# A change to a kernel

A Trainium2 kernel in raw Bass. Each change is traced through the code before it is run; then its result is given, and at the end why.

## The inputs

From the reference program:

~~~python
kernel_name = 'mk_flamingo_gated_d1_seqx_r4_e9f7d0'
~~~

The reference program's inputs, by name, type and shape:

~~~text
x: float32 [4, 512, 256]
ctx_1024: float32 [4, 512, 256]
mask_Bx1xSxS2_ik1: int32 [4, 1, 512, 512]
g_xattn: float32 [1]
g_ffn: float32 [1]
L0_xattn_adj: float32 [512, 512]
L0_xattn_Wq: float32 [256, 256]
L0_xattn_bq: float32 [256]
L0_xattn_Wk: float32 [256, 256]
L0_xattn_bk: float32 [256]
L0_xattn_Wv: float32 [256, 256]
L0_xattn_bv: float32 [256]
L0_xattn_Wo: float32 [256, 256]
L0_xattn_bo: float32 [256]
L0_ffn_gate_w: float32 [8, 256]
L0_ffn_w1: float32 [8, 256, 1024]
L0_ffn_b1: float32 [8, 1024]
L0_ffn_w2: float32 [8, 1024, 256]
L0_ffn_b2: float32 [8, 256]
~~~

## The kernel

This version passes the check below. Parts that the changes do not touch are left out, as marked.

~~~python
from contextlib import ExitStack
import concourse.bass as bass
from concourse import mybir
ALU = mybir.AluOpType
ACT = mybir.ActivationFunctionType
AX = mybir.AxisListType
F32 = mybir.dt.float32
BF16 = mybir.dt.bfloat16
I32 = mybir.dt.int32
ds = bass.ds
P = 128
EPS = 1e-5
SHUT = 1e28
BIG = 3e38
K_PARTS = (3, 3, 2)
PAIRS = sum(K_PARTS)
def build(nc, x, ctx_in, mask, g_xattn, g_ffn, adj, Wq, bq, Wk, bk, Wv, bv, Wo, bo,
          gate_w, w1, b1, w2, b2, out):
    B, S, E = x.shape
    X, _, DFF = w1.shape
    D = P // PAIRS
    H = E // D
    QT = S // P
    EC = E // P
# ... lines 25 to 37 left out
    NG = H // HG
# ... lines 39 to 45 left out
    assert (D, H, E, S) == (16, 16, 256, 512)
# ... lines 47 to 71 left out
    TAIL_A = [(15, "heads", 0), (18, "heads", 1), (23, "turn", 0), (25, "turn", 1), (29, "out", 0),
              (33, "out", 1), (38, "normed", 0), (41, "normed", 1), (43, "gate", (0, 1)), (51, "rank", 0)]
# ... lines 74 to 79 left out
    LAST_USES = sorted([(10, "values", 0), (11, "values", 1), (13, "heads", 0), (14, "heads", 1), (16, "turn", 0),
                        (18, "turn", 1), (20, "out", 0), (22, "out", 1), (27, "normed", 0), (29, "normed", 1),
                        (31, "gate", (0, 1)), (39, "rank", 0), (45, "heads", 2), (46, "heads", 3), (48, "turn", 2),
# ... lines 83 to 113 left out
    with ExitStack() as st:
        def sb(name, shape, dt=F32):
            return st.enter_context(nc.sbuf_tensor(name, shape, dt))
        def sem(name):
            return st.enter_context(nc.semaphore(name))
        w2s = sb("w2s", [P, X, FC, E])
        stack = w2s[:].rearrange("p x c e -> p (x c e)").bitcast(BF16).rearrange(
            "p (b t h s) -> p b t h s", b=2, t=2, h=H)
# ... lines 122 to 127 left out
        vals = sb("vals", [P, QT, H, VW])
# ... lines 129 to 135 left out
        xT = sb("xT", [P, EC, S])
# ... lines 137 to 141 left out
        ident = sb("ident", [P, P])
# ... lines 143 to 154 left out
        tg = sb("tg", [P, 2])
# ... lines 156 to 166 left out
        xgT = xT[:].rearrange("p k (u t) -> p u k t", u=4)[:, 0:2]
        orow = cT[:, 0].rearrange("p (u e) -> p u e", u=2)
        eout = cT[:].rearrange("p k s -> p (k s)").rearrange("p (u e) -> p u e", u=EOUT)
        spare = parts[:].rearrange("p t m a s -> p (t m a s)").bitcast(F32)
        ew1 = [adjr[:].rearrange("p t s -> p (t s)").rearrange("p (k f) -> p k f", k=EC),
               spare[:, 0:EC * DFF].rearrange("p (k f) -> p k f", k=EC), w1s[:, 2], w1s[:, 3]]
        erow = [(spare[:, EC * DFF + 2 * E * u:EC * DFF + 2 * E * u + E],
                 spare[:, EC * DFF + 2 * E * u + E:EC * DFF + 2 * E * (u + 1)]) for u in range(2)]
        erow.append((xT[:, 0, S - E:S], xT[:, 1, S - E:S]))
        ytmp = cT[:, 1].rearrange("p (u e) -> p u e", u=2)
        rinv = sb("rinv", [P, 2, H])
        st2 = sb("st2", [P, 2, 6])
        mv2 = sb("mv2", [P, 2, 2])
        rstd2 = sb("rstd2", [P, 2])
        ids = sb("ids", [P, B + 1, QT], I32)
        pair = sb("pair", [P, QT, 2], I32)
        posi = sb("posi", [P, QT], I32)
        empty = sb("empty", [P, TOK * X // P, 2], I32)
        slots = sb("slots", [P, SLOTS_R, 2], I32)
        eid = sb("eid", [P, SLOTS_R], I32)
        base_i = sb("base_i", [P, SLOTS_R], I32)
        gidx = sb("gidx", [P, 2], I32)
        eidx = sb("eidx", [P, EARLY], I32)
        least, done, stepd = (sb(n, [P, X]) for n in ("least", "done", "stepd"))
        xidx = sb("xidx", [P, 2], I32)
        sidx = sb("sidx", [P, 2], I32)
        ltri = sb("ltri", [P, P], BF16)
        ones = sb("ones", [P, P], BF16)
        onehot = sb("onehot", [P, QT, X], BF16)
        seven = sb("seven", [P, X])
        region = sb("region", [P, X])
        region0 = sb("region0", [P, X])
        thr = sb("thr", [P, NT])
        slotn = sb("slotn", [P, SLOTS_R])
        live = sb("live", [P, B + 1])
        dead = sb("dead", [P, B + 1])
        iot = sb("iot", [P, SLOTS_R], I32)
        key, place = (sb(n, [P, QT, X]) for n in ("key", "place"))
        mx, sm, em, km, wt, posf = (sb(n, [P, QT]) for n in ("mx", "sm", "em", "km", "wt", "posf"))
        cnt, tiles, end, end2, span = (sb(n, [P, X]) for n in ("cnt", "tiles", "end", "end2", "span"))
        cmp_t = sb("cmp_t", [P, X, NT])
        cmp_s = sb("cmp_s", [P, SLOTS_R, X])
        ef, bf = sb("ef", [P, SLOTS_R]), sb("bf", [P, SLOTS_R])
        bank = [st.enter_context(nc.psum_tensor(f"bank{i}", [P, 512], F32)) for i in range(8)]
        sc_bank, tr_bank, pv_bank, sp_bank = bank[0:NS], bank[NS:NS + NTB], bank[5], bank[6:8]
        part_d = nc.dram_tensor("part_d", [2, 2, 3, H, D, S], BF16, kind="Internal").ap()
        x1_d = nc.dram_tensor("x1_d", [TOK + 1, E], F32, kind="Internal").ap()
        xn_d = nc.dram_tensor("xn_d", [TOK + 1, E], F32, kind="Internal").ap()
        slot_d = nc.dram_tensor("slot_d", [X * TOK + P, 2], I32, kind="Internal").ap()
        x_v = x.rearrange("b (t p) e -> b p t e", p=P)
        c_v = ctx_in.rearrange("b (t p) e -> b p t e", p=P)
        m_v = mask.rearrange("b o (t p) s -> b p (o t) s", p=P)
        adj_v = adj.rearrange("(t p) s -> p t s", p=P)
        xt_v = x.rearrange("b (t p) e -> (b t) p e", p=P)
        out_v = out.rearrange("b s e -> (b s) e")
        w1_v = w1.rearrange("x (k p) f -> x p k f", p=P)
        (s_small, s_gatew, s_bcast, s_x, s_ctx, s_mask, s_const, s_m, s_stat, s_mv, s_rstd,
         s_xn, s_p0, s_rest, s_p1, s_parts, s_stack, s_adjm, s_penal, s_v, s_score,
         s_xT, s_masked, s_shact, s_shpool, s_trans, s_cact, s_abs, s_pv, s_osb, s_tg, s_vinit, s_first) = [
            sem(n) for n in (
                "small", "gatew", "bcast", "x", "ctx", "mask", "const", "m", "stat", "mv",
                "rstd", "xn", "p0", "rest", "p1", "parts", "stack", "adjm", "penal", "v",
                "score", "xT", "masked", "shact", "shpool", "trans", "cact", "abs", "pv", "osb", "tg", "vinit", "first")]
        s_wraw = [sem(f"wraw{w}") for w in range(4)]
        s_waited = [sem("waited0"), sem("waited1")]
        s_partd, t_x, t_out = ([sem(f"{n}{k}") for k in range(2)] for n in ("partd", "t_xres", "t_out"))
        s_adj = sem("adj")
        r_fill, f_free = sem("r_fill"), sem("f_free")
        s_eps, t_eps, s_half = sem("eps"), sem("t_eps"), sem("half")
        s_md = [sem("md0"), sem("md1")]
        (t_rinv, t_attn, t_atT, t_x1, t_stat, t_mv, t_rstd, t_row, t_x2T, t_rowfree, r_dve, t_ones) = [
            sem("t_" + n) for n in (
                "rinv", "attn", "atT", "x1", "stat", "mv", "rstd", "row", "x2T", "rowfree", "r_dve", "ones")]
        (r_exp, r_sub, r_oh, r_pair, r_scat, r_free, r_ids, r_init, r_eid, r_w2,
         r_b2, r_mx, r_st, r_wt) = [sem("r_" + n) for n in (
             "exp", "sub", "oh", "pair", "scat", "free", "ids", "init", "eid",
             "w2", "b2", "mx", "st", "wt")]
        r_slots = [sem("r_slots0"), sem("r_slots1")]
        (f_xt, f_xgT, f_h, f_hT, f_y, f_tmp, f_out, f_gi, f_xi, f_si) = [
            sem("f_" + n) for n in ("xt", "xgT", "h", "hT", "y", "tmp", "out", "gi", "xi", "si")]
        e_dve, e_eid, e_slots, e_idx = (sem("e_" + n) for n in ("dve", "eid", "slots", "idx"))
        e_w1 = [sem(f"e_w1{u}") for u in range(len(ew1))]
        e_row, e_x1 = ([sem(f"e_{n}{u}") for u in range(EROWS)] for n in ("row", "x1"))
        e_sc = [sem(f"e_sc{u}") for u in range(EOUT)]
        f_w1 = [sem("f_w1_0"), sem("f_w1_1")]
        f_row = [sem("f_row0"), sem("f_row1")]
        f_x1 = [sem("f_x1_0"), sem("f_x1_1")]
        f_sc = [sem("f_sc0"), sem("f_sc1")]
        def xg_bank(u):
            return bank[0][:, u * E:(u + 1) * E]
        def h_bank(u, c):
            return bank[1 + 2 * u + c // 4][:, (c % 4) * P:(c % 4 + 1) * P]
        def y_bank(u):
            return bank[5 + u][:, 0:E]
        def early_y_bank(s):
            return y_bank(0 if s == 1 else s % 2)
        block = st.enter_context(nc.Block())
        def wait_apart(eng, s, value):
            eng.wait_ge(s, value)
            eng.sem_inc(s_waited[eng is nc.vector], 1)
        STACKED = 16 * 2 * PAIRS
        PARTED = 16 * EC
        def tile_of(n):
            g, r = divmod(n % TILES, TPG)
            qh, hg = divmod(g, NG)
            q2, j = divmod(r, HG)
            return g, qh * QPG + q2, q2, hg * HG + j, j
        @block.sync
        def _(sp):
            def load_w(n):
                sp.dma_start(wraw[:, n], (Wq, Wk, Wv, Wo)[n].rearrange("(m p) e -> p m e", p=P)
                             ).then_inc(s_wraw[n], 16)
            sp.dma_start(xin[:], x_v[0]).then_inc(s_x, 16)
            load_w(0)
            sp.dma_start(cin[:], c_v[0]).then_inc(s_ctx, 16)
            load_w(1)
            sp.dma_start(rowsm[0:X * FC, :], b1.rearrange("x (c p) -> (x c) p", p=P)).then_inc(s_small, 16)
            sp.dma_start(rowsm[X * FC:X * FC + EC, :], bq.rearrange("(c p) -> c p", p=P)).then_inc(s_small, 16)
            sp.dma_start(rowsm[X * FC + EC:X * FC + 2 * EC, :], bk.rearrange("(c p) -> c p", p=P)).then_inc(s_small, 16)
            sp.dma_start(maski[:], m_v[0]).then_inc(s_mask, 16)
            sp.dma_start(adjr[:], adj_v).then_inc(s_adj, 16)
            load_w(2)
            load_w(3)
            sp.dma_start(gate_r, gate_w).then_inc(s_gatew, 16)
            for dst, src in ((bvb[:], bv), (bob[:], bo)):
                sp.dma_start(dst, src.rearrange("(o e) -> o e", o=1).to_broadcast([P, E])).then_inc(s_bcast, 16)
            for n, g in enumerate((g_xattn, g_ffn)):
                sp.dma_start(gr[:, n:n + 1], g.rearrange("(o e) -> o e", o=1).to_broadcast([P, 1])).then_inc(s_bcast, 16)
            def part_out(b, par, m, t):
                sp.wait_ge(s_parts, b * 4 + (2 * m + t + 1))
                sp.dma_start(part_d[par, t, :, m * (H // EC):(m + 1) * (H // EC)].rearrange(
                    "o a h d s -> (o h d) a s"), parts[:, t, m]).then_inc(s_partd[t], 16)
            def stack_in(par, t, h0, h1, done):
                rank = 0
                for q_part, n in enumerate(K_PARTS):
                    for k_part in range(n):
                        src = part_d[par, t, (q_part, k_part)[t], h0:h1].rearrange("o h d s -> (o d) h s")
                        sp.dma_start(stack[rank:P:PAIRS, par, t, h0:h1].rearrange(
                            "p o h s -> p (o h) s"), src).then_inc(done, 16)
                        rank += 1
            sp.wait_ge(s_xT, 2)
            sp.dma_start(xin[:], x_v[1]).then_inc(s_x, 16)
            sp.wait_ge(s_xT, 4)
            sp.dma_start(cin[:], c_v[1]).then_inc(s_ctx, 16)
            for m in range(EC):
                for t in range(2):
                    part_out(0, ds(0, 1), m, t)
                for t in range(2):
                    sp.wait_ge(s_partd[t], 16 * (m + 1))
                    stack_in(ds(0, 1), t, m * H // EC, (m + 1) * H // EC, (s_first, s_stack)[m])
            def load_xres(t, u):
                sp.dma_start(xres[:, u], xt_v[ds(t, 1)].rearrange("b p e -> p (b e)")).then_inc(t_x[u], 16)
            def rows_out(b, t, k):
                u = k % 2
                sp.wait_ge(t_row, b * 4 + k + 1)
                sp.dma_start(x1_d[ds((t + u) * P, P), :], rows[:, u, 0:E]).then_inc(t_out[u], 16)
                sp.dma_start(xn_d[ds((t + u) * P, P), :], rows[:, u, E:2 * E]).then_inc(t_out[u], 16)
            def next_xres(b, nxt, k):
                sp.wait_ge(t_x1, b * 4 + k + 1)
                if nxt is not None:
                    load_xres(nxt + k % 2, k % 2)
            def rows_free(b, k):
                for u in range(2):
                    sp.wait_ge(t_out[u], b * 64 + (16 * k + 32))
                    sp.wait_ge(t_x2T, b * 4 + k + u + 1)
                    sp.sem_inc(t_rowfree, 1)
            def tail_pair(b, t, k, nxt):
                for u in range(2):
                    next_xres(b, nxt, k + u)
                for u in range(2):
                    rows_out(b, t, k + u)
                rows_free(b, k)
            def load_x(b):
                sp.wait_ge(s_xT, (b - 1) * 4 + 2)
                sp.dma_start(xin[:], x_v[ds(b, 1)].rearrange("b p t e -> p (b t) e")).then_inc(s_x, 16)
            def load_ctx(b):
                sp.wait_ge(s_xT, (b - 1) * 4 + 4)
                sp.dma_start(cin[:], c_v[ds(b, 1)].rearrange("b p t e -> p (b t) e")).then_inc(s_ctx, 16)
            for u in range(2):
                load_xres(NT - 2 + u, u)
            for b in range(B - 1):
                t, par = b * QT, ds((b + 1) % 2, 1)
                sp.wait_ge(s_adjm, b * QT + QT)
                sp.dma_start(maski[:], m_v[ds(b + 1, 1)].rearrange("b p t e -> p (b t) e")).then_inc(s_mask, 16)
                if b + 2 < B:
                    load_x(b + 2)
                    load_ctx(b + 2)
                part_out(b + 1, par, 0, 0)
                next_xres(b, t, 0)
                part_out(b + 1, par, 0, 1)
                next_xres(b, t, 1)
                part_out(b + 1, par, 1, 0)
                rows_out(b, (t + (NT - 2)) % NT, 0)
                rows_out(b, (t + (NT - 2)) % NT, 1)
                part_out(b + 1, par, 1, 1)
                for side in range(2):
                    sp.wait_ge(s_partd[side], (b + 1) * PARTED + PARTED)
                    stack_in(par, side, 0, H, s_stack)
                rows_free(b, 0)
                tail_pair(b, t, 2, t + 2)
            def load_w2(e):
                sp.dma_start(w2s[:, e], w2[e].rearrange("(c p) f -> p c f", p=P)).then_inc(r_w2, 16)
            last = B - 1
            tail_pair(last, last * QT - 2, 0, last * QT)
            sp.wait_ge(s_score, last * TILES)
            for e in range(X // 2):
                load_w2(e)
            sp.wait_ge(s_adjm, B * QT)
            sp.dma_start(b2b, b2.rearrange("(o x) e -> o (x e)", o=1).to_broadcast([P, X * E]).rearrange(
                "p (x e) -> p x e", x=X)).then_inc(r_b2, 16)
            def early_w1(s):
                u = s % len(ew1)
                e = sp.value_load(eid[0:1, s:s + 1], min_val=0, max_val=X - 1)
                sp.dma_start(ew1[u], w1_v[ds(e, 1)].rearrange("x p k f -> p (x k) f")).then_inc(e_w1[u], 16)
            sp.wait_ge(s_parts, B * 4)
            for t in range(2):
                sp.wait_ge(s_partd[t], B * PARTED)
            sp.wait_ge(e_eid, 1)
            for s in range(2):
                early_w1(s)
            sp.wait_ge(s_score, last * TILES + 3 * TILES // 4)
            for e in range(X // 2, X, 2):
                load_w2(e)
            sp.wait_ge(r_scat, B * (16 * QT))
            for s in range(EARLY):
                at = sp.value_load(base_i[0:1, s:s + 1], min_val=0, max_val=X * TOK)
                sp.dma_start(slots[:, s], slot_d[ds(at, P), :]).then_inc(e_slots, 16)
            tail_pair(last, last * QT, 2, last * QT + 2)
            sp.wait_ge(s_score, B * TILES)
            for e in range(X // 2 + 1, X, 2):
                load_w2(e)
            sp.wait_ge(s_pv, B * GROUPS)
            for s in range(2, 4):
                early_w1(s)
            sp.wait_ge(f_h, FC)
            early_w1(4)
            rows_out(B, NT - 2, 0)
            rows_out(B, NT - 2, 1)
            rows_free(B, 0)
            def load_slots(j, v, after=None):
                at = sp.value_load(base_i[0:1, ds(j + EARLY, 1)], min_val=0, max_val=X * TOK)
                if after is not None:
                    sp.wait_ge(f_xt, after + EARLY)
                sp.dma_start(slots[:, ds(j + EARLY, 1), :].rearrange("p s a -> p (s a)"),
                             slot_d[ds(at, P), :]).then_inc(r_slots[v], 16)
            def load_w1(j, v, after=None):
                e = sp.value_load(eid[0:1, ds(j + EARLY, 1)], min_val=0, max_val=X - 1)
                if after is not None:
                    sp.wait_ge(f_h, FC * (after + EARLY))
                sp.dma_start(w1s[:, v], w1_v[ds(e, 1)].rearrange("x p k f -> p (x k) f")).then_inc(f_w1[v], 16)
            sp.wait_ge(r_eid, 1)
            for v in range(2):
                load_w1(v, v)
            sp.wait_ge(r_scat, (B + 1) * (16 * QT))
            for v in range(2):
# ... lines 422 to 431 left out
        def _(po):
            po.memset(ident[:], 0.0).then_inc(s_const, 1)
            po.memset(ones[:], 1.0).then_inc(s_const, 1)
# ... lines 435 to 437 left out
            po.affine_select(out=ident[:], in_=ident[:], compare_op=ALU.not_equal, fill=1.0, base=0,
                             pattern=[[-1, P]], channel_multiplier=1).then_inc(s_const, 1)
            po.memset(vals[:], 0.0).then_inc(s_vinit, 1)
# ... lines 441 to 447 left out
            po.wait_ge(s_vinit, 1)
            po.memset(vals[:, :, :, D:D + 1], 1.0).then_inc(s_vinit, 1)
            po.affine_select(out=ltri[:], in_=ones[:], compare_op=ALU.is_gt, fill=0.0, base=0,
# ... lines 451 to 502 left out
            def pairs(b):
                po.tensor_copy(pair[:, :, 0], ids[:, ds(b, 1), :].rearrange("p b t -> p (b t)")).then_inc(r_ids, 1)
# ... lines 505 to 535 left out
            def step(b, n, last=False):
                if (n < TILES or not last) and n % 8 not in ACT_SHIFTS:
                    m = n % TILES % NB
                    wait_apart(po, s_masked, b * TILES + n + 1)
                    po.tensor_scalar(prob[:, m], prob[:, m], -1.0, negmax[:, m:m + 1], ALU.mult, ALU.add
                                     ).then_inc(s_shpool, 1)
# ... lines 542 to 559 left out
                if n in MASK_STEPS:
                    qt = MASK_STEPS[n]
                    if qt % 2 == 0:
                        wait_apart(po, s_masked, b * TILES + (qt // 2 + 1) * (TILES // 2))
# ... lines 564 to 592 left out
            def gather_normed(j, i, v):
                wait_apart(po, r_slots[v], i * 16 + 16)
                po.tensor_copy(gidx[:, v:v + 1], slots[:, ds(j + EARLY, 1), 0]).then_inc(f_gi, 1)
                wait_apart(po, f_gi, j + 1)
                po.indirect_dma_start(rows[:, v, E:2 * E], None, xn_d,
                                      bass.IndirectOffsetOnAxis(ap=gidx[:, v:v + 1], axis=0)
                                      ).then_inc(f_row[v], 16)
            def gather_x(j, i, v):
                po.tensor_copy(xidx[:, v:v + 1], slots[:, ds(j + EARLY, 1), 0]).then_inc(f_xi, 1)
                wait_apart(po, f_xi, j + 1)
                po.indirect_dma_start(rows[:, v, 0:E], None, x1_d,
                                      bass.IndirectOffsetOnAxis(ap=xidx[:, v:v + 1], axis=0)
                                      ).then_inc(f_x1[v], 16)
            def scatter_index(j, v):
                po.tensor_copy(sidx[:, v:v + 1], slots[:, ds(j + EARLY, 1), 0]).then_inc(f_si, 1)
            def scatter(j, v):
                wait_apart(po, f_si, j + 1)
                po.indirect_dma_start(out_v, bass.IndirectOffsetOnAxis(ap=sidx[:, v:v + 1], axis=0),
                                      orow[:, v], None, bounds_check=TOK - 1,
                                      oob_is_err=False).then_inc(f_sc[v], 16)
            def scattered(i, v):
                po.wait_ge(f_sc[v], i * 16 + 16)
                po.sem_inc(f_free, 1)
            for v in range(2):
                gather_normed(v, 0, v)
            for v in range(2):
                gather_x(v, 0, v)
            early_scatter(4)
            def hand_on(j, i, v, gi, first=False, more=True):
                if more:
                    wait_apart(po, f_xt, j + (EARLY + 1))
                    gather_normed(j + 2, gi, v)
                scatter_index(j, v)
                if not first:
                    scattered(i, 1 - v)
                wait_apart(po, f_out, j + (EARLY + 1))
                if more:
                    gather_x(j + 2, gi, v)
                scatter(j, v)
            hand_on(0, 0, 0, 1, first=True)
            with po.Fori(0, LATE // 2 - 2) as i:
                hand_on(i * 2 + 1, i, 1, i + 1)
                hand_on(i * 2 + 2, i, 0, i + 2)
            hand_on(LATE - 3, (LATE - 4) // 2, 1, LATE // 2 - 1)
            for j in range(LATE - 2, LATE):
                hand_on(j, (j - 1) // 2, j % 2, None, more=False)
        @block.tensor
        def _(pe):
            def bank_free(b, i):
                k = PRE + i
                if b > 0 or k >= 2:
                    pe.wait_ge(s_md[k % 2], free(b, i))
                return sp_bank[k % 2]
            pe.wait_ge(s_const, 3)
            def turn_w(w, i):
                pe.wait_ge(s_wraw[w], 16)
                o = bank_free(0, i)
                for k in range(EC):
                    for m in range(EC):
# ... lines 652 to 658 stand in the diff
            pe.transpose(bank_free(0, setup_at("small"))[:, 0:nr], rowsm, ident[0:nr, 0:nr]).then_inc(s_m, 1)
            def turn_in(b, i, src, k):
                o = bank_free(b, i)
                for t in range(QT):
                    mm = pe.transpose(o[:, t * P:(t + 1) * P], src[:, t, k * P:(k + 1) * P], ident[:])
                mm.then_inc(s_m, 1)
            def project(b, i, w, src, m, k):
                o = bank_free(b, i) if k == 0 else sp_bank[i % 2]
                mm = pe.matmul(o[:], wT[:, w, k, m * P:(m + 1) * P], src[:, k],
                               start=k == 0, stop=k == EC - 1)
                if k == EC - 1:
                    mm.then_inc(s_m, 1)
            def next_use(b, i, what, k, nxt):
                if what == "next x":
                    if k == 0:
                        pe.wait_ge(s_xn, nxt * QT + QT)
                    turn_in(b, i, xin, k)
                if what == "next ctx":
                    if k == 0:
                        pe.wait_ge(s_ctx, nxt * 16 + 16)
                    turn_in(b, i, cin, k)
                if what == "next q":
                    if k == 0:
                        pe.wait_ge(s_xT, nxt * 4 + 2)
                    project(b, i, 0, xT, k, 0)
                if what == "next k":
                    if k == 0:
                        pe.wait_ge(s_xT, nxt * 4 + 4)
                    project(b, i, 1, cT, k, 0)
            def next_rest(b, i, what, k):
                if what == "next q":
                    project(b, i, 0, xT, k, 1)
                if what == "next k":
                    project(b, i, 1, cT, k, 1)
            def values(b, i, h):
                o = bank_free(b, i)
                for t in range(2):
                    for k in range(EC):
                        mm = pe.matmul(o[:, t * E:(t + 1) * E], cT[:, k, (2 * h + t) * P:(2 * h + t + 1) * P],
                                       wT[:, 2, k], start=k == 0, stop=k == EC - 1)
                mm.then_inc(s_m, 1)
            def tail_use(b, i, what, k):
                if what == "rank":
                    pe.wait_ge(r_oh, b + 1)
                    o = bank_free(b, i)
                    for t in range(QT):
                        pe.matmul(o[:, QT * X:(QT + 1) * X], ones[:], onehot[:, t], start=t == 0,
                                  stop=t == QT - 1)
                    pe.matmul(o[:, 0:QT * X], ltri[:], onehot[:].rearrange("p t x -> p (t x)"), start=True,
                              stop=False)
                    for t in range(QT - 1):
                        for t2 in range(t + 1, QT):
                            mm = pe.matmul(o[:, t2 * X:(t2 + 1) * X], ones[:], onehot[:, t], start=False,
                                           stop=t == QT - 2)
# ... lines 713 to 721 left out
                    mm.then_inc(s_m, 1)
                    return
                u = k % 2
                if what == "heads":
                    o = bank_free(b, i)
                    for a in range(NG):
                        mm = pe.transpose(o[:, a * P:(a + 1) * P], o_sb[:, a, int(k < 2), u * P:(u + 1) * P],
                                          ident[:])
                if what == "turn":
                    pe.wait_ge(t_attn, b * 4 + k + 1)
                    o = bank_free(b, i)
                    for c in range(EC):
                        mm = pe.transpose(o[:, c * P:(c + 1) * P], attn[:, u, c * P:(c + 1) * P], ident[:])
                if what == "out":
                    pe.wait_ge(t_atT, b * 4 + k + 1)
                    o = bank_free(b, i)
                    for c in range(EC):
                        mm = pe.matmul(o[:, 0:E], atT[:, u, c], wT[:, 3, c], start=c == 0, stop=c == EC - 1)
                if what == "normed":
                    pe.wait_ge(t_row, b * 4 + k + 1)
                    o = bank_free(b, i)
                    for c in range(EC):
                        mm = pe.transpose(o[:, c * P:(c + 1) * P], rows[:, u, E + c * P:E + (c + 1) * P],
                                          ident[:])
                mm.then_inc(s_m, 1)
            def scores(b, par, n):
                g, qt, q2, h, j = tile_of(n)
                m = n % TILES % NS
                if before(n, NS) is not None:
                    pe.wait_ge(s_masked, b * TILES + (before(n, NS) + 1))
                q = stack[:, par, 0, h, qt * P:(qt + 1) * P].rearrange("p o q -> p (o q)")
                k = stack[:, par, 1, h, :].rearrange("p o q -> p (o q)")
                pe.matmul(sc_bank[m][:], q, k, start=True, stop=True).then_inc(s_score, 1)
            def transposes(b, n):
                if n % 8 in ACT_SHIFTS:
                    pe.wait_ge(s_shact, b * act_shifts(TILES) + act_shifts(n + 1))
                else:
                    pe.wait_ge(s_shpool, b * pool_shifts(TILES) + pool_shifts(n + 1))
                if n >= NTB:
                    pe.wait_ge(s_cact, b * TILES + (n - NTB + 1))
                for c in range(QT):
                    mm = pe.transpose(tr_bank[n % NTB][:, c * P:(c + 1) * P], prob[:, n % TILES % NB, c * P:(c + 1) * P],
                                      ident[:])
                mm.then_inc(s_trans, 1)
            def weigh(b, g, c):
                if c == 0:
                    pe.wait_ge(s_cact, b * TILES + TPG * (g + 1))
                    pe.wait_ge(s_osb, b * GROUPS + (g + 2))
                hg = g % NG
                for j in range(HG):
                    mm = pe.matmul(pv_bank[32 * j:32 * j + 32, (g % 2) * HALF:(g % 2 + 1) * HALF],
                                   vals[:, c, hg * HG + j, :], pt[:, g % 2, c, j, :],
                                   start=c == 0, stop=c == QT - 1)
                if c == QT - 1:
                    mm.then_inc(s_pv, 1)
            def step(b, n, uses, last=False):
                if n < TILES or not last:
                    if n == 0:
                        pe.wait_ge(s_first, STACKED)
                    if n in (2 * TPG, TILES):
                        pe.wait_ge(s_stack, b * STACKED + (n // TILES + 1) * STACKED)
                    scores(b, ds((b + n // TILES) % 2, 1), n)
                if LT <= n and (n < TILES + LT or not last):
                    transposes(b, n - LT)
                if n >= LP + TPG and (n - LP) % TPG in (0, 2):
                    g, c = divmod(n - LP - TPG, TPG)
                    if g == 0 and c == 0:
                        pe.wait_ge(s_v, b * 2 + 2)
                    weigh(b, g, c)
                    weigh(b, g, c + 1)
                for i, what, k in at_step(uses, n - 1):
                    if what.startswith("next"):
                        next_rest(b, i, what, k)
                for i, what, k in at_step(uses, n):
                    if what == "heads" and k == 2:
                        pe.wait_ge(s_osb, b * GROUPS + (NG + 2))
                    if what == "values":
                        values(b, i, k)
                    elif what.startswith("next"):
# ... lines 801 to 806 stand in the diff
            turn_w(2, setup_at("Wv"))
            turn_w(3, setup_at("Wo"))
            pe.wait_ge(s_gatew, 16)
            o = bank_free(0, setup_at("gate"))
            for k in range(EC):
# ... lines 812 to 817 stand in the diff
                for n in range(LAG, LAG + TILES):
                    step(b, n, USES)
            def early_turn(s):
                pe.wait_ge(e_row[s % EROWS], 16 * (s // EROWS + 1))
                for k in range(EC):
                    mm = pe.transpose(xg_bank(s % 2)[:, k * P:(k + 1) * P],
                                      erow[s % EROWS][1][:, k * P:(k + 1) * P], ident[:])
                mm.then_inc(f_xt, 1)
            def early_hidden(s, half):
                u = s % 2
                w = s % len(ew1)
                if half == 0:
                    pe.wait_ge(e_w1[w], 16 * (s // len(ew1) + 1))
                    pe.wait_ge(f_xgT, s + 1)
                for c in range(half * FC // 2, (half + 1) * FC // 2):
                    for k in range(EC):
                        mm = pe.matmul(h_bank(u, c), ew1[w][:, k, c * P:(c + 1) * P], xgT[:, u, k],
                                       start=k == 0, stop=k == EC - 1)
                    mm.then_inc(f_h, 1)
            def early_y(s, half):
                u = s % 2
                e = pe.value_load(eid[0:1, s:s + 1], min_val=0, max_val=X - 1)
                if half == 0:
                    pe.wait_ge(f_tmp, s + (2 if s in (1, 2) else 1))
                    pe.wait_ge(r_w2, 16 * X)
                for c in range(half * FC // 2, (half + 1) * FC // 2):
                    pe.wait_ge(f_hT, s * FC + c + 1)
                    w = w2s[:, ds(e, 1), c, :].rearrange("p x e -> p (x e)")
                    mm = pe.matmul(early_y_bank(s), hT[:, u, c], w, start=c == 0, stop=c == FC - 1)
                if half == 1:
                    mm.then_inc(f_y, 1)
            def last_tail(what, k=0):
                i = next(i for i, (n, w, a) in enumerate(TAIL_A) if w == what and (what == "gate" or a == k))
                tail_use(B, i + LAST_SHIFT, what, TAIL_A[i][2])
            for n in range(LAG, TILES + LT):
                step(B - 1, n, LAST_USES, True)
            pe.wait_ge(s_masked, B * TILES)
            pe.wait_ge(e_eid, 1)
            early_turn(0)
            for c in range(QT):
                weigh(B - 1, GROUPS - 1, c)
            early_hidden(0, 0)
            pe.wait_ge(s_osb, B * GROUPS + 2)
            last_tail("heads", 0)
            last_tail("heads", 1)
            early_hidden(0, 1)
            early_turn(1)
            last_tail("turn", 0)
            last_tail("turn", 1)
            early_hidden(1, 0)
            last_tail("out", 0)
            last_tail("out", 1)
            early_hidden(1, 1)
            early_y(0, 0)
# ... lines 872 to 879 left out
            last_tail("rank")
# ... lines 881 to 889 left out
            def turn_rows(i, v):
                pe.wait_ge(f_row[v], i * 16 + 16)
                for k in range(EC):
                    mm = pe.transpose(xg_bank((v + EARLY) % 2)[:, k * P:(k + 1) * P], rows[:, v, E + k * P:E + (k + 1) * P],
                                      ident[:])
                mm.then_inc(f_xt, 1)
            def expert(j, i, v, last=False):
                u = (v + EARLY) % 2
                e = pe.value_load(eid[0:1, ds(j + EARLY, 1)], min_val=0, max_val=X - 1)
# ... lines 899 to 908 left out
                for c in range(FC):
                    pe.wait_ge(f_hT, j * FC + (EARLY * FC + c + 1))
                    mm = pe.matmul(y_bank(u), hT[:, u, c],
                                   w2s[:, ds(e, 1), c, :].rearrange("p x e -> p (x e)"),
# ... lines 913 to 923 left out
        def _(act):
# ... lines 925 to 932 left out
            act.activation(colsm[:], sp_bank[small % 2][:, 0:X * FC + 2 * EC], ACT.Copy).then_inc(s_tg, 1)
            act.wait_ge(s_tg, 1)
            act.activation(bqc, bqc, ACT.Copy, scale=float(D) ** -0.5).then_inc(s_md[small % 2], 1)
            act.wait_ge(s_md[small % 2], free(0, small) + 1)
            def next_use(b, i, what, k, nxt):
                o = sp_bank[i % 2]
                act.wait_ge(s_m, ready(b, i))
                if what in ("next x", "next ctx"):
                    dst = xT if what == "next x" else cT
                    act.activation(dst[:, k], o[:], ACT.Copy).then_inc(s_xT, 1)
                    act.wait_ge(s_xT, nxt * 4 + (1 if what == "next x" else 3) + k)
# ... lines 944 to 950 left out
            def tail_use(b, i, what, k):
# ... lines 952 to 954 left out
                dst, done = (atT, t_atT) if what == "turn" else (x2T, t_x2T)
                act.activation(dst[:, k % 2], sp_bank[i % 2][:, 0:E].rearrange("p (k q) -> p k q", k=EC),
                               ACT.Copy).then_inc(done, 1)
                act.wait_ge(done, b * 4 + k + 1)
# ... lines 959 to 962 left out
            def take_abs(b, qt):
                if qt == 0:
                    act.wait_ge(s_mask, b * 16 + 16)
                act.activation(maski[:, qt].bitcast(F32), maski[:, qt], ACT.Abs).then_inc(s_abs, 1)
            def shut_out(b, qt):
                act.wait_ge(s_abs, b * QT + qt + 1)
                act.activation(maski[:, qt].bitcast(F32), maski[:, qt].bitcast(F32), ACT.Relu, scale=-SHUT,
                               bias=shut[:]).then_inc(s_penal, 1)
            def step(b, n, uses, last=False):
                c = n - LE
                if 0 <= c and (c < TILES or not last):
                    g, qt, q2, h, j = tile_of(c)
                    act.wait_ge(s_trans, b * TILES + c + 1)
                    if c >= 2 * TPG:
                        act.wait_ge(s_pv, b * GROUPS + (c // TPG - 1))
                    act.activation(pt[:, g % 2, :, j, q2 * P:(q2 + 1) * P],
                                   tr_bank[c % NTB][:].rearrange("p (c q) -> p c q", c=QT),
                                   ACT.Exp).then_inc(s_cact, 1)
                if n >= LO + TPG and (n - LO) % TPG == 0:
                    g = (n - LO) // TPG - 1
                    act.wait_ge(s_pv, b * GROUPS + g + 1)
                    act.activation(o_sb[:, g % NG, g // NG], pv_bank[:, (g % 2) * HALF:(g % 2 + 1) * HALF],
                                   ACT.Copy).then_inc(s_osb, 1)
# ... lines 986 to 999 left out
                if (n < TILES or not last) and n % 8 in ACT_SHIFTS:
                    m = n % TILES % NB
                    act.wait_ge(s_masked, b * TILES + n + 1)
                    act.activation(prob[:, m], prob[:, m], ACT.Identity, scale=-1.0,
                                   bias=negmax[:, m:m + 1]).then_inc(s_shact, 1)
# ... lines 1005 to 1017 left out
            act.activation(tg[:], gr[:], ACT.Tanh).then_inc(s_tg, 1)
# ... lines 1019 to 1027 left out
            def hidden(s, u, e, half):
                act.wait_ge(f_h, s * FC + (half + 1) * (FC // 2))
                for c in range(half * FC // 2, (half + 1) * FC // 2):
                    act.activation(hT[:, u, c], h_bank(u, c), ACT.Relu, bias=b1c[:, ds(e * FC + c, 1)]
                                   ).then_inc(f_hT, 1)
            def expert_of(s):
                return act.value_load(eid[0:1, ds(s, 1)], min_val=0, max_val=X - 1)
# ... lines 1035 to 1040 left out
            act.wait_ge(s_pv, B * GROUPS)
            act.activation(o_sb[:, (GROUPS - 1) % NG, (GROUPS - 1) // NG],
                           pv_bank[:, (GROUPS - 1) % 2 * HALF:((GROUPS - 1) % 2 + 1) * HALF], ACT.Copy).then_inc(s_osb, 1)
# ... lines 1044 to 1067 left out
            def expert(j, v, last=False):
                u = (v + EARLY) % 2
                e = act.value_load(eid[0:1, ds(j + EARLY, 1)], min_val=0, max_val=X - 1)
# ... lines 1071 to 1082 left out
        def _(ve):
# ... lines 1084 to 1113 left out
            def tail_use(b, i, what, k):
                o = sp_bank[i % 2]
                if what == "heads":
# ... lines 1117 to 1121 left out
                    ve.tensor_tensor(attn[:, u].rearrange("p (h d) -> p h d", d=D), o4[:, :, 0:D],
                                     rinv[:, u].rearrange("p (h o) -> p h o", o=1).to_broadcast([P, H, D]),
# ... lines 1124 to 1126 left out
                if what == "out":
# ... lines 1128 to 1134 left out
                    ve.scalar_tensor_tensor(out=r[:, 0:E], in0=r[:, 0:E], scalar=tg[:, 0:1], in1=xres[:, u],
# ... lines 1136 to 1141 left out
                if what == "rank":
# ... lines 1143 to 1178 left out
            def route_first(b):
                link(ve.tensor_tensor(key[:], key[:], per_expert(seven[:]), ALU.mult), b)
                link(ve.tensor_reduce(km[:], key[:], AX.X, ALU.max), b)
                ve.scalar_tensor_tensor(out=onehot[:], in0=key[:], scalar=live[:, ds(b, 1)], in1=per_tile(km[:]),
                                        op0=ALU.mult, op1=ALU.is_equal).then_inc(r_oh, 1)
            def route_weight(b):
                link(ve.reciprocal(wt[:], sm[:]), b)
                link(ve.tensor_tensor(wt[:], wt[:], em[:], ALU.mult), b)
                ve.tensor_scalar(pair[:].bitcast(F32)[:, :, 1], wt[:], tg[:, 1:2], None, ALU.mult).then_inc(r_wt, 1)
            def place_tokens(b, i, o):
# ... lines 1189 to 1196 left out
                ve.tensor_scalar(posi[:], posf[:], dead[:, ds(b, 1)], None, ALU.add).then_inc(r_pair, 1)
# ... lines 1198 to 1215 left out
            def early_sum(src, dst, n):
                early(ve.tensor_copy(dst[:, 0:n], src[:, 0:n]))
                early(ve.tensor_tensor(dst[:, n:], src[:, n:], src[:, 0:X - n], ALU.add))
# ... lines 1219 to 1229 left out
            def early_least():
                early(ve.tensor_scalar(least[:], end[:], float(EARLY), None, ALU.min))
                early(ve.tensor_copy(done[:, 0:1], least[:, 0:1]))
            def early_done():
                early(ve.tensor_tensor(done[:, 1:], least[:, 1:], least[:, 0:X - 1], ALU.subtract))
                early(ve.tensor_tensor(stepd[:, 0:X - 1], done[:, 1:], done[:, 0:X - 1], ALU.subtract))
            def early_last():
                early(ve.tensor_scalar(stepd[:, X - 1:], done[:, X - 1:], -1.0, None, ALU.mult))
                early(ve.tensor_scalar(least[:, 0:1], done[:, 0:1], float(P), None, ALU.mult))
# ... lines 1239 to 1242 left out
            def step(b, n, uses, last=False):
                if n < TILES or not last:
# ... lines 1245 to 1248 left out
                    if before(n, NB) is not None:
                        ve.wait_ge(s_trans, b * TILES + (before(n, NB) + 1))
                    wait_apart(ve, s_score, b * TILES + n + 1)
                    ve.tensor_tensor_reduce(out=prob[:, m % NB], in0=sc_bank[m % NS][:], in1=adjm[:, qt],
                                            scale=-1.0, scalar=BIG, op0=ALU.add, op1=ALU.min,
                                            accum_out=negmax[:, m % NB:m % NB + 1]).then_inc(s_masked, 1)
# ... lines 1255 to 1324 left out
            ve.wait_ge(s_tg, 2)
            ve.wait_ge(s_bcast, 64)
            ve.wait_ge(s_vinit, 2)
# ... lines 1328 to 1332 left out
            ve.sem_inc(s_osb, 2)
# ... lines 1334 to 1342 left out
            def expert_out(s, e, y, x, o, w):
                ve.tensor_tensor(o, y, b2b[:, ds(e, 1), :].rearrange("p x e -> p (x e)"), ALU.add).then_inc(f_tmp, 1)
# ... lines 1345 to 1372 left out
            last_rank = last_tail("rank")
# ... lines 1374 to 1385 left out
            then(ve.tensor_tensor(tiles[:], tiles[:], done[:], ALU.subtract))
            then(ve.scalar_tensor_tensor(out=span[:], in0=tiles[:], scalar=-float(P), in1=stepd[:], op0=ALU.mult, op1=ALU.add))
            src, dst = tiles, end
            step = 1
            while step < X:
                then(ve.tensor_copy(dst[:, 0:step], src[:, 0:step]))
                then(ve.tensor_tensor(dst[:, step:], src[:, step:], src[:, 0:X - step], ALU.add))
                src, dst = dst, end2 if dst is end else end
                step *= 2
            cmp_l, slot_l, ef_l, bf_l = cmp_s[:, 0:LATE_R], slotn[:, 0:LATE_R], ef[:, 0:LATE_R], bf[:, 0:LATE_R]
            then(ve.tensor_tensor(cmp_l, slot_l.rearrange("p (s o) -> p s o", o=1).to_broadcast([P, LATE_R, X]),
                                  src[:].rearrange("p (o x) -> p o x", o=1).to_broadcast([P, LATE_R, X]), ALU.is_ge))
# ... lines 1398 to 1406 left out
            def expert(j, i, v):
                e = ve.value_load(eid[0:1, ds(j + EARLY, 1)], min_val=0, max_val=X - 1)
                ve.wait_ge(f_y, j + (EARLY + 1))
                ve.wait_ge(f_x1[v], i * 16 + 16)
                ve.tensor_tensor(ytmp[:, v], y_bank((v + EARLY) % 2),
                                 b2b[:, ds(e, 1), :].rearrange("p x e -> p (x e)"), ALU.add).then_inc(f_tmp, 1)
                ve.wait_ge(f_tmp, j + (EARLY + 3))
                ve.wait_ge(f_free, j + 1)
                ve.scalar_tensor_tensor(out=orow[:, v], in0=ytmp[:, v],
                                        scalar=slots[:].bitcast(F32)[:, ds(j + EARLY, 1), 1], in1=rows[:, v, 0:E],
# ... lines 1417 to 1441 left out
~~~

## The check

Each version is built for the chip and then run in the instruction-level simulator with its race detector on. The run must end, and the outputs must be finite and agree with the reference within bounds. A version can fail by a data race, a semaphore race, a deadlock, NaN or inf, wrong values, a read of memory that it has not written, or a refusal by the build. The simulator fills memory that was never written with NaN and refuses most reads of bytes that still belong to an earlier tile.

## Change 1, to the kernel above

~~~diff
--- before.py
+++ after.py
@@ -652,7 +652,12 @@
                         mm = pe.transpose(o[:, k * E + m * P:k * E + (m + 1) * P],
                                           wraw[:, w, m, k * P:(k + 1) * P], ident[:])
                 mm.then_inc(s_m, 1)
+            def keep_busy(n):
+                for _ in range(n):
+                    pe.matmul(bank[0][:, 0:2 * P], ones[:], ident[:].bitcast(BF16), start=True, stop=True)
+            keep_busy(15)
             turn_w(0, setup_at("Wq"))
+            keep_busy(16)
             turn_w(1, setup_at("Wk"))
             pe.wait_ge(s_small, 48)
             nr = X * FC + 2 * EC
@@ -801,6 +806,7 @@
                         next_use(b, i, what, k, b + 1)
                     else:
                         tail_use(b, i, what, k)
+            keep_busy(8)
             for j, (n, what, k) in enumerate(NEXT_USES):
                 next_use(0, first_next(j), what, k, 0)
                 next_rest(0, first_next(j), what, k)
@@ -812,6 +818,9 @@
                 mm = pe.transpose(o[:, k * X:(k + 1) * X], gate_r[:, k * P:(k + 1) * P], ident[0:X, 0:X])
             mm.then_inc(s_m, 1)
             pe.wait_ge(t_ones, 2)
+            for d in range(1, 2 * PAIRS):
+                pe.wait_ge(s_first, 16 * d)
+                keep_busy(5)
             for n in range(LAG):
                 step(0, n, USES)
             for b in range(B - 1):
~~~

### Trace

1. The diff, hunk by hunk.
 - Hunk 1: defines `keep_busy(n)`, which issues n matmuls into `bank[0][:, 0:2 * P]` from `ones` and a bf16 view of `ident`. It adds 15 calls before `turn_w(0, ...)` and 16 before `turn_w(1, ...)`. No semaphore is touched.
 - Hunk 2: `keep_busy(8)` before the `NEXT_USES` loop.
 - Hunk 3: after `pe.wait_ge(t_ones, 2)`, a loop d = 1..15 with `pe.wait_ge(s_first, 16 * d)` and `keep_busy(5)`. Touches `s_first` and bank 0.

2. Operand legality. `ones` is `[P, P]` BF16; `ident` is `[P, P]` F32, so the bitcast is `[128, 256]` BF16. The output is `[128, 256]` fp32, 1 KiB of a 2 KiB bank, with 256 moving columns against a limit of 512. Both operands are bf16 in SBUF and the output is fp32 in PSUM. The shapes agree: contraction 128, M 128, N 256.

3. Are the operands written before the first read? Pool issues `po.memset(ident[:], 0.0).then_inc(s_const, 1)`, `po.memset(ones[:], 1.0).then_inc(s_const, 1)`, then `affine_select(out=ident[:] ...)` with another increment. The PE holds `pe.wait_ge(s_const, 3)` ahead of `turn_w`, so ahead of the first `keep_busy`. Three is reached with all three done, unless lines 435-437 add an increment; the old transposes already read `ident` on this same wait. Pool's later use of `ones` for `ltri` is only a read. An fp32 1.0 is 0x3F800000, giving bf16 halves 0.0 and 1.0, so the sums are 0 or 1 and no NaN arises.

4. Does bank 0 collide with another engine? `sc_bank` is `bank[0:NS]`, so bank 0 is score bank 0. The setup work goes through `bank_free`, which returns `sp_bank`, banks 6 and 7. Bank 0 is read by VectorE in `tensor_tensor_reduce` only after `wait_apart(ve, s_score, b * TILES + n + 1)`, and `s_score` is first raised by `scores` in `step(0, 0)`, issued after every `keep_busy`. `xg_bank` uses bank 0 only at the end. The Trainium skill's PSUM page says matmuls start and complete in program order, so these writes land before the first score. That score has `start=True`, so the leftover 0/1 values are overwritten. No printed line puts another engine there early.

5. Can the new waits hang? In `stack_in`, K_PARTS (3, 3, 2) gives 8 DMAs per t. With m = 0 and two values of t, 16 DMAs each add 16 to `s_first`: 256 in all. `STACKED` = 16 * 2 * 8 = 256. The new waits run 16, 32, ..., 240, all below 256. `step(0, 0)` already waits for 256 with the same PE work issued ahead of it, so nothing waits in a circle.

6. Is each intermediate value of `s_first` met by one definite increment? SP runs `sp.wait_ge(s_partd[t], 16 * (m + 1))`, then issues eight `sp.dma_start(stack[rank:P:PAIRS, ...]).then_inc(done, 16)` with no wait between them. All eight can be in flight on `s_first`, and t = 1 adds eight more without any wait on the first group's completion.

7. First trip: the wait for 16. The Trainium skill's DMA page states that completion is not FIFO per issuing engine, that a DMA's increment arrives in pieces, and that with two DMAs in flight on one semaphore an intermediate threshold can pass before the earlier DMA has landed. So 16 may come from rank 0, from rank 3, or from pieces of several. Middle trip: 128 can be met by the t = 0 group or by a mix containing t = 1 pieces. Last trip: 240 can be met with any one DMA outstanding. Only 256 is definite.

8. Does it help that no data is used on these waits? The dummy matmuls read only `ones` and `ident`, so values stay right, and `step(0, 0)` still waits for the full 256. Yet a semaphore check concerns which increments can satisfy a wait, whatever follows it. The kernel keeps to definite totals where lines are printed: `s_small` at 48 after three DMAs, `t_out[u]` in 32s after two, and separate semaphores in `e_w1`, `e_row`, `r_slots`. The pair `(s_first, s_stack)[m]` likewise splits overlapping groups. The new waits break that habit.

9. Weighing. Bank 0, operands and progress close. The unordered DMA increments meeting waits at 16..240 remain, present on every schedule as 16 DMAs share the semaphore. The forecast is a semaphore race reported at the new `s_first` waits, with correct values otherwise; the doubt is whether the detector overlooks a wait that guards no data.

Verdict before the run: it fails with a semaphore race (chance of passing: 17 in 100).

### Result

The version failed with a semaphore race.

~~~text
SemaphoreRace: PE (I-2020) waits for semaphore $132 first >= 16, which can be met by SP (I-77) (incremented it to 16) and also by SP (I-89) (incremented it to 192): on hardware the wait may pass after either.
~~~

## Trying a fix

Steps 6 and 7 found this. Semaphore $132 is `s_first`; I-2020 is the d = 1 wait for 16, and SP's I-77 and I-89 are the first and twelfth unordered increments. The repair needs ordered counts: `s_partd[0]` and `s_partd[1]` at 16.

~~~diff
--- before.py
+++ after.py
@@ -819,7 +819,7 @@
             mm.then_inc(s_m, 1)
             pe.wait_ge(t_ones, 2)
-            for d in range(1, 2 * PAIRS):
-                pe.wait_ge(s_first, 16 * d)
-                keep_busy(5)
+            for side in range(2):
+                pe.wait_ge(s_partd[side], 16)
+                keep_busy(5 * (PAIRS - 1 + side))
             for n in range(LAG):
                 step(0, n, USES)
~~~

SP itself waits for `s_partd[side]` at 16 before it issues the m = 1 `part_out` on that semaphore, so every later increment follows the counted one. All 75 matmuls remain, as 35 and 40, while `s_first` is awaited only at 256. Both new waits are already prerequisites of that total, so no new cycle arises. Bank 0 is unchanged. The remaining doubt is a second fault hidden by the first, which the traced operands make unlikely. Chance of passing: 90 in 100.

The patched version passed the check.

The run confirms that the race on `s_first` is gone and that no second fault hid behind it; it was not run on a chip. The patch cures the fault for the check. Both new waits were already prerequisites of the 256, so no real order is added. Given up is the pacing by arriving `stack_in` loads: all 75 matmuls may now finish before the first load lands. No other printed place needs mending.

## Why change 1 failed

The rule comes from the message: a wait that any of several unordered increments can meet is refused. An uncounted increment is safe when it is ordered after the wait or after the increments counted. Before the change `s_first` was awaited only at `STACKED`, its full total. A chip's data would not be harmed: the dummy matmuls read only `ones` and `ident`, and `step(0, 0)` still waited for 256.

On a chip. Only the checker objects to this; by the code and the pages no harm to the result on a chip follows (not run).

The trace in hindsight. Steps 6 and 7 decided it, and they hold. Step 1 is loose in words: `keep_busy(15)` and `keep_busy(16)` are one call each, which issue 15 and 16 matmuls. Step 3 leaned on the left-out lines 435-437 for the count of 3 on `s_const`. The result settles step 9's doubt: the detector does object to a wait that guards no data. The patched version keeps every `keep_busy` matmul, so the operand and bank 0 concerns of steps 2 to 4 raised no complaint there.

To carry over. When a change adds waits at intermediate values of a semaphore that several in-flight DMAs increment, check whether any DMA other than the intended one can supply that count. Wait for the full total, for the full sum of a semaphore per group, or for a count whose later increments are ordered after the wait or after the increments that it counts.
